# A change to a kernel

A Trainium2 kernel in Tile for eight cores. Each change is traced through the code before it is run; then its result is given, and at the end why.

## The inputs

From the reference program:

~~~python
kernel_name = 'mk_adaln_d1_jaxref_r8_700f6c'
~~~

The reference program's inputs, by name, type and shape, before any split over the cores:

~~~text
L0_attn_hidden_states: bfloat16 [4, 1024, 128]
L0_attn_Wqkv: bfloat16 [384, 128]
L0_attn_bqkv: bfloat16 [384]
L0_attn_Wd: bfloat16 [128, 128]
L0_attn_bd: bfloat16 [128]
L0_ffn_Wq: bfloat16 [512, 128]
L0_ffn_keys: bfloat16 [4, 128, 2, 64]
L0_ffn_down_embed: bfloat16 [2048, 128]
L0_ffn_up_embed: bfloat16 [2048, 128]
L0_ffn_Wg: bfloat16 [512, 128]
L0_ffn_Wu: bfloat16 [512, 128]
L0_ffn_Wd: bfloat16 [128, 512]
L0_c: bfloat16 [4, 128]
L0_wmod: bfloat16 [128, 768]
~~~

## The kernel

This version passes the check below.

~~~python
import math
import numpy as np
import ml_dtypes
import concourse.bass as bass
import concourse.tile as tile
from concourse import mybir
from concourse.kernels.custom_comms.mesh import tile_mesh_allgather_device, tile_mesh_alltoall_device
BF = mybir.dt.bfloat16
F32 = mybir.dt.float32
U32 = mybir.dt.uint32
Alu = mybir.AluOpType
Act = mybir.ActivationFunctionType
AX = mybir.AxisListType
GRP = [list(range(8))]
NF = 15
def input_shard_spec():
    return {}
def _consts():
    cols = {}
    parts = []
    pos = 0
    def put(name, arr):
        nonlocal pos
        a = np.zeros((128, arr.shape[1]), np.float32)
        a[: arr.shape[0]] = arr
        cols[name] = (pos, arr.shape[1])
        parts.append(a)
        pos += arr.shape[1]
    put("ident", np.eye(128))
    loc = np.arange(128) % 32
    put("maskL", (np.arange(32)[None] < loc[:, None]).astype(np.float32))
    put("bones", np.repeat(np.eye(4), 32, 0))
    put("eye32", (np.arange(32)[None] == loc[:, None]).astype(np.float32))
    put("iota", np.tile(np.arange(128, dtype=np.float32)[None], (128, 1)))
    put("oneB", np.stack([(np.arange(128) // 32 == b) for b in range(4)]).astype(np.float32))
    c14 = np.zeros((128, 4))
    c14[14::32, 2:4] = 1.0
    put("c14", c14)
    t = np.arange(1024, dtype=np.float32)
    C, S = np.cos(t), np.sin(t)
    Tq = np.zeros((128, 1024))
    Tk = np.zeros((128, 1024))
    sc = 8.0 ** -0.5
    for hh in range(4):
        o = 32 * hh
        Tq[o : o + 2] = C
        Tq[o + 2 : o + 8] = 1
        Tq[o + 8 : o + 10] = C
        Tq[o + 10] = -S
        Tq[o + 11] = S
        Tq[o + 12] = -S
        Tq[o + 13] = S
        Tk[o : o + 2] = C
        Tk[o + 2 : o + 8] = 1
        Tk[o + 8] = -S
        Tk[o + 9] = S
        Tk[o + 10 : o + 12] = C
        Tk[o + 12] = -S
        Tk[o + 13] = S
        Tk[o + 14] = 1
    put("Tq", Tq * sc)
    put("Tk", Tk)
    cb = np.concatenate(parts, 1)
    qf = list(range(8)) + [0, 1, 1, 0, 1, 0]
    kf = list(range(8)) + [1, 0, 0, 1, 1, 0]
    arr = np.zeros((2, 128, 576), np.float32)
    for half in range(2):
        for g in range(2):
            for hh in range(4):
                head = half * 8 + hh * 2 + g
                for f in range(14):
                    arr[half, head * 8 + qf[f], g * 128 + hh * 32 + f] = 1
                    arr[half, head * 8 + kf[f], 256 + g * 128 + hh * 32 + f] = 1
        for c in range(64):
            arr[half, half * 64 + c, 512 + c] = 1
    bf = ml_dtypes.bfloat16
    return cb.astype(bf), cols, arr.reshape(256, 576).astype(bf)
def kernel(tc, ins, outs):
    nc = tc.nc
    out = outs[0]
    x = ins["L0_attn_hidden_states"]
    cb_np, CC, arr_np = _consts()
    NCB = cb_np.shape[1]
    cbd = nc.inline_tensor(cb_np, name="cbtab")
    arrd = nc.inline_tensor(arr_np, name="arrtab")
    pid = nc.partition_id()
    bidx = pid // 2
    half = pid % 2
    def mm(o, l, r, start=True, stop=True, **k):
        return nc.tensor.matmul(o, l, r, start=start, stop=stop, skip_group_check=True, **k)
    sp_cm = tc.sbuf_pool(name="main", bufs=1)
    sp = sp_cm.__enter__()
    cb = sp.tile([128, NCB], BF, name="cb")
    arr = sp.tile([128, 576], BF, name="arr")
    wqkv = sp.tile([128, 3, 128], BF, name="wqkv")
    bqkv = sp.tile([128, 3], BF, name="bqkv")
    wmod = sp.tile([128, 768], BF, name="wmod")
    call = sp.tile([4, 128], BF, name="call")
    cown = sp.tile([128, 1], BF, name="cown")
    xres = sp.tile([128, 4, 128], BF, name="xres")
    wd_n = sp.tile([128, 128], BF, name="wd_n")
    bd = sp.tile([1, 128], BF, name="bd")
    rla = tc.sbuf_pool(name="rolla", bufs=2)
    ra = rla.__enter__()
    rl = tc.sbuf_pool(name="roll", bufs=2)
    rp = rl.__enter__()
    x_sb = rp.tile([128, 8, 128], BF, name="x_sb", tag="SW")
    xn = rp.tile([128, 8, 128], BF, name="xn", tag="SW")
    down_n = rp.tile([128, 16, 128], BF, name="down_n", tag="Q", bufs=1)
    stg = rp.tile([128, 32, 128], BF, name="stg", tag="Y", bufs=1)
    wq_n, keys_n, wg_n, wu_n, wdf_n = (stg[:, 4 * k : 4 * k + 4, :] for k in range(5))
    up_n = sp.tile([128, 16, 128], BF, name="up_n")
    def C(name, rows=128, a=0, n=None):
        p, w = CC[name]
        return cb[0:rows, p + a : p + a + (w if n is None else n)]
    c0 = CC["Tq"][0]
    nc.sync.dma_start(out=x_sb[:], in_=x[bass.ds(bidx, 1), :, :].rearrange("o (n p) d -> p (o n) d", p=128))
    nc.scalar.dma_start(out=cb[:, 0:c0], in_=cbd[:, 0:c0])
    nc.sync.dma_start(out=arr[:], in_=arrd[bass.ds(half * 128, 128), :])
    nc.scalar.dma_start(out=wqkv[:], in_=ins["L0_attn_Wqkv"].rearrange("(s p) d -> p s d", p=128))
    nc.sync.dma_start(out=cown[:], in_=ins["L0_c"][bass.ds(bidx, 1), :].rearrange("o p -> p o"))
    nc.scalar.dma_start(out=wmod[:], in_=ins["L0_wmod"][:, :])
    nc.sync.dma_start(out=bqkv[:], in_=ins["L0_attn_bqkv"].rearrange("(s p) -> p s", p=128))
    nc.scalar.dma_start(out=cb[:, c0:NCB], in_=cbd[:, c0:NCB])
    nc.sync.dma_start(out=call[:], in_=ins["L0_c"][:, :])
    nc.sync.dma_start(out=wd_n[:], in_=ins["L0_attn_Wd"][:, :])
    nc.sync.dma_start(out=bd[:], in_=ins["L0_attn_bd"].rearrange("(o d) -> o d", o=1))
    for t in range(4):
        nc.gpsimd.dma_start(out=xres[:, t, :], in_=x[:, bass.ds(pid * 32 + 256 * t, 32), :])
    wq = ins["L0_ffn_Wq"].rearrange("(p h n) d -> p n h d", p=2, h=4)
    nc.sync.dma_start(out=wq_n[0:64], in_=wq[0])
    nc.sync.dma_start(out=wq_n[64:128], in_=wq[1])
    nc.sync.dma_start(out=keys_n, in_=ins["L0_ffn_keys"].rearrange("h k p n -> k h (p n)"))
    nc.sync.dma_start(out=down_n[:], in_=ins["L0_ffn_down_embed"].rearrange("(a p) d -> p a d", p=128))
    nc.sync.dma_start(out=up_n[:], in_=ins["L0_ffn_up_embed"].rearrange("(a p) d -> p a d", p=128))
    nc.sync.dma_start(out=wg_n, in_=ins["L0_ffn_Wg"].rearrange("(a p) d -> p a d", p=128))
    nc.sync.dma_start(out=wu_n, in_=ins["L0_ffn_Wu"].rearrange("(a p) d -> p a d", p=128))
    nc.sync.dma_start(out=wdf_n, in_=ins["L0_ffn_Wd"].rearrange("d (n k) -> d n k", k=128))
    ident = C("ident")
    iota = C("iota")
    hT = sp.tile([128, 1024], BF, name="hT")
    QF = [sp.tile([128, 1024], BF, name=f"QF{g}") for g in range(2)]
    KF = [sp.tile([128, 1024], BF, name=f"KF{g}") for g in range(2)]
    AV = [sp.tile([128, 64], BF, name=f"AV{i}") for i in range(8)]
    Ep = sp.tile([128, 4, 8, 2, 32], BF, name="Ep")
    dInit = sp.tile([128, 8, 72], BF, name="dInit")
    ones = sp.tile([128, 1], BF, name="ones")
    nc.vector.memset(ones[:], 1.0)
    ones1 = sp.tile([1, 128], BF, name="ones1")
    nc.vector.memset(ones1[:], 1.0)
    nhalf = sp.tile([128, 8], F32, name="nhalf")
    nc.gpsimd.memset(nhalf[:], -0.5)
    send = [sp.tile([64, 8, 32], BF, name=f"send{t}") for t in range(4)]
    recv = [sp.tile([64, 8, 32], BF, name=f"recv{t}") for t in range(4)]
    modv = sp.tile([128, 2], F32, name="modv")
    MOD = sp.tile([128, 512], F32, name="MOD")
    wdT = sp.tile([64, 2, 128], BF, name="wdT")
    BIAS = sp.tile([128, 128], F32, name="BIAS")
    fl3 = lambda t: t.rearrange("p a b -> p (a b)")
    def silu_small(dst, src, shape, tagn):
        th = sp.tile(shape, F32, name="th" + tagn)
        nc.scalar.activation(th[:], src, Act.Tanh, scale=0.5)
        nc.vector.tensor_scalar(th[:], th[:], 1.0, 0.5, Alu.add, Alu.mult)
        nc.vector.tensor_tensor(dst, th[:], src, Alu.mult)
    pcm = tc.psum_pool(name="ps", bufs=1)
    pp = pcm.__enter__()
    state = {"att": True, "n": 0}
    def S4(nm="S"):
        return pp.tile([128, 4, 512], F32, name=nm, tag="S")
    def TF(nm="TF", shape=(128, 8, 64), dt=F32):
        return pp.tile(list(shape), dt, name=nm, tag="TF")
    def TU(nm="TU", shape=(128, 8, 32), dt=F32):
        return pp.tile(list(shape), dt, name=nm, tag="TU")
    def RAt(nm="RA", shape=(128, 128), dt=F32):
        return pp.tile(list(shape), dt, name=nm, tag="RA")
    def Wt(nm="w", shape=(128, 512), dt=F32):
        tag = "w"
        if not state["att"]:
            state["n"] += 1
            tag = ("w", "TF", "TU", "RA")[state["n"] % 4]
        return pp.tile(list(shape), dt, name=nm, tag=tag)
    scown = sp.tile([128, 1], BF, name="scown")
    st = sp.tile([128, 8, 6], F32, name="st")
    mv = sp.tile([128, 8, 2], F32, name="mv")
    rstd = sp.tile([128, 8], F32, name="rstd")
    WA = sp.tile([128, 576], BF, name="WA")
    BA = sp.tile([128, 4], F32, name="BA")
    prod = sp.tile([128, 2, 512], BF, name="prod")
    dE = sp.tile([128, 8, 8], F32, name="dE")
    Vs = sp.tile([128, 64, 8], F32, name="Vs")
    gate = {}
    def stats(c):
        ns = range(c * 4, c * 4 + 4)
        for n in ns:
            nc.vector.bn_stats(st[:, n, :], x_sb[:, n, :])
        for n in ns:
            nc.vector.bn_aggr(mv[:, n, :], st[:, n, :])
        r = slice(c * 4, c * 4 + 4)
        nc.vector.tensor_scalar(rstd[:, r], mv[:, r, 1], 1e-5, None, Alu.add)
        gate["pool"] = nc.gpsimd.tensor_tensor(rstd[:, r], rstd[:, r], nhalf[:, r], Alu.pow)
    stats(0)
    silu_small(scown[:], cown[:], [128, 1], "a")
    mps = TU("mps", (128, 2))
    mm(mps[:, 0:1], wmod[:, 0:128], scown[:])
    mm(mps[:, 1:2], wmod[:, 128:256], scown[:], start=False)
    nc.vector.tensor_copy(modv[:, 0:1], mps[:, 0:1])
    nc.vector.tensor_scalar(modv[:, 1:2], mps[:, 1:2], 1.0, None, Alu.add)
    wps = Wt("wps")
    mm(wps[:, 0:256], wqkv[:, 0, :], arr[:, 0:256])
    mm(wps[:, 256:512], wqkv[:, 1, :], arr[:, 256:512], start=False)
    nc.scalar.copy(WA[:, 0:512], wps[:])
    wps2 = Wt("wps2")
    mm(wps2[:, 0:64], wqkv[:, 2, :], arr[:, 512:576])
    nc.scalar.copy(WA[:, 512:576], wps2[:, 0:64])
    bps = RAt("bps")
    for o in range(4):
        mm(bps[:, o : o + 1], arr[:, o * 128 : o * 128 + 128], bqkv[:, o // 2 : o // 2 + 1], start=(o == 0))
    nc.vector.tensor_tensor(BA[:], bps[:, 0:4], C("c14"), Alu.add)
    stats(1)
    def lnorm(c):
        tp = (TF, TU)[c]("tp", (128, 512), BF)
        for n in range(c * 4, c * 4 + 4):
            gate["dve"] = nc.vector.tensor_scalar(xn[:, n, :], x_sb[:, n, :], mv[:, n, 0:1], rstd[:, n : n + 1], Alu.subtract, Alu.mult)
            gate["pe"] = nc.tensor.transpose(tp[:, (n % 4) * 128 : (n % 4) * 128 + 128], xn[:, n, :], ident)
        gate["act"] = nc.scalar.activation(hT[:, c * 512 : c * 512 + 512], tp[:], Act.Identity, bias=modv[:, 0:1], scale=modv[:, 1:2])
    def feats(c):
        cs = slice(c * 512, c * 512 + 512)
        fps = S4("fp")
        for g in range(2):
            for a, (F, T) in enumerate(((QF, "Tq"), (KF, "Tk"))):
                o = a * 2 + g
                fp = fps[:, o, :]
                mm(fp, WA[:, o * 128 : o * 128 + 128], hT[:, cs])
                if a == 0:
                    nc.vector.scalar_tensor_tensor(F[g][:, cs], fp, BA[:, o : o + 1], C(T)[:, cs], Alu.add, Alu.mult)
                else:
                    fa = rp.tile([128, 512], BF, name="fa")
                    nc.scalar.activation(fa[:], fp, Act.Identity, bias=BA[:, o : o + 1])
                    nc.vector.tensor_tensor(F[g][:, cs], fa[:], C(T)[:, cs], Alu.mult)
    def diagv(c):
        vp = TF("vp", (128, 4, 64))
        for n in range(4):
            mm(vp[:, n, :], hT[:, (c * 4 + n) * 128 : (c * 4 + n) * 128 + 128], WA[:, 512:576], start=(n == 0))
        dg = Wt("dg", (128, 32))
        for g in range(2):
            cs = slice(c * 512, c * 512 + 512)
            nc.vector.tensor_tensor(prod[:, g, :], QF[g][:, cs], KF[g][:, cs], Alu.mult)
            for i in range(4):
                k = i * 128
                mm(dg[:, i * 8 + g : i * 8 + 8 : 2], prod[:, g, k : k + 128], C("bones"), start=(g == 0 and i == 0))
        r = slice(c * 4, c * 4 + 4)
        nc.scalar.activation(fl3(dE[:, r, :]), dg[:], Act.Exp)
        nc.scalar.copy(fl3(Vs[:, c * 32 : c * 32 + 32, :]), fl3(vp[:]))
        nc.vector.tensor_tensor(
            dInit[:, r, 0:64].rearrange("p i (h c) -> p i h c", c=8),
            Vs[:, c * 32 : c * 32 + 32, :].rearrange("p (i h) c -> p i h c", i=4),
            dE[:, r, :].unsqueeze(3).to_broadcast([128, 4, 8, 8]),
            Alu.mult,
        )
    def packed(c):
        ep = S4("ep")
        for i in range(4):
            for g in range(2):
                for hh in range(4):
                    r = slice(32 * hh, 32 * hh + NF)
                    for s in range(4):
                        sl = slice((c * 4 + i) * 128 + 32 * s, (c * 4 + i) * 128 + 32 * s + 32)
                        o = (i * 2 + g) * 32
                        mm(ep[32 * s : 32 * s + 32, hh, o : o + 32], QF[g][r, sl], KF[g][r, sl], start=(i == 0 and g == 0))
        for hp in range(2):
            nc.scalar.activation(
                Ep[:, hp * 2 : hp * 2 + 2, c * 4 : c * 4 + 4].rearrange("p h b c d -> p h (b c d)"), ep[:, hp * 2 : hp * 2 + 2, 0:256], Act.Exp
            )
    ETs, TPs = {}, {}
    def scores(i):
        ETs[i] = ET = ra.tile([128, i + 1, 8, 128], BF, name=f"ET{i}", tag=f"ET{i % 4}", bufs=1)
        qs = slice(i * 128, i * 128 + 128)
        for j0 in range(0, i + 1, 4):
            nj = min(4, i + 1 - j0)
            for g in range(2):
                s4 = S4("s_")
                for jj in range(nj):
                    for hh in range(4):
                        r = slice(32 * hh, 32 * hh + NF)
                        js = slice((j0 + jj) * 128, (j0 + jj) * 128 + 128)
                        mm(s4[:, hh, jj * 128 : jj * 128 + 128], KF[g][r, js], QF[g][r, qs], start=(jj == 0))
                for hp in range(2):
                    h = hp * 4 + g
                    nc.scalar.activation(
                        ET[:, j0 : j0 + nj, h : h + 3 : 2, :].rearrange("p j a q -> p a j q"),
                        s4[:, hp * 2 : hp * 2 + 2, 0 : nj * 128].rearrange("p a (j q) -> p a j q", q=128),
                        Act.Exp,
                    )
                yield 1
    def tphase(i):
        ET = ETs[i]
        EpL = ra.tile([128, 4, 2, 32], BF, name="EpL")
        nc.gpsimd.tensor_tensor(
            EpL[:], Ep[:, :, i, :, :], C("maskL").unsqueeze(1).to_broadcast([128, 8, 32]).rearrange("p (a b) d -> p a b d", a=4), Alu.mult
        )
        dZ = ra.tile([128, 8], F32, name="dZ")
        nc.vector.reduce_sum(dZ[:], EpL[:].rearrange("p a b d -> p (a b) d"), axis=AX.X)
        nc.gpsimd.tensor_tensor(dInit[:, i, 64:72], dZ[:], dE[:, i, :], Alu.add)
        Z = TU("Z", (128, 8))
        mm(Z[:], ident, dInit[:, i, 64:72])
        for j in range(i):
            for h in range(8):
                mm(Z[:, h : h + 1], ET[:, j, h, :], ones[:, 0:1], start=False)
        for s in range(1, 4):
            for h in range(8):
                mm(Z[32 * s : 32 * s + 32, h : h + 1], ET[0 : 32 * s, i, h, 32 * s : 32 * s + 32], ones[0 : 32 * s, 0:1], start=False)
        yield 1
        Zi = ra.tile([128, 8], F32, name="Zi", bufs=3)
        nc.vector.reciprocal(Zi[:], Z[:])
        F = ra.tile([128, 8, 32], BF, name="F0")
        FT = ra.tile([128, 8, 32], BF, name="FT0")
        nc.gpsimd.tensor_tensor(F[:], EpL[:].rearrange("p a b d -> p (a b) d"), Zi[:].unsqueeze(2).to_broadcast([128, 8, 32]), Alu.mult)
        nc.vector.transpose(fl3(FT[:]), fl3(F[:]))
        FTT = ra.tile([128, 8, 64], BF, name="FTT1")
        nc.gpsimd.tensor_tensor(FTT[:, :, 32:64], FT[:], C("eye32").unsqueeze(1).to_broadcast([128, 8, 32]), Alu.add)
        NT, cur = FT, F
        for k in range(1, 6):
            lo, hi = (0 if k < 5 else 32), (32 if k == 1 else 64)
            pa = TF()
            for h in range(8):
                for s in range(4):
                    r = slice(32 * s, 32 * s + 32)
                    rhs = NT[r, h, :] if k == 1 else FTT[r, h, lo:hi]
                    mm(pa[r, h, lo:hi], cur[r, h, :], rhs, start=(h == 0))
            if k == 5:
                TT = ra.tile([128, 8, 32], BF, name="T5", bufs=3)
                nc.vector.tensor_tensor(TT[:], pa[:, :, 32:64], FTT[:, :, 32:64], Alu.add)
                break
            new = ra.tile([128, 8, 64], BF, name=f"FTT{k + 1}") if k > 1 else FTT
            nxt = ra.tile([128, 8, 32], BF, name=f"F{k}")
            nc.scalar.copy(new[:, :, 0:32], pa[:, :, 0:32])
            nc.vector.transpose(nxt[:], new[:, :, 0:32])
            if k > 1:
                nc.vector.tensor_tensor(new[:, :, 32:64], pa[:, :, 32:64], FTT[:, :, 32:64], Alu.add)
            FTT, cur = new, nxt
            yield 1
        TPs[i] = TT, Zi
        yield 1
    def chain(i):
        ET, (TT, Zi) = ETs[i], TPs[i]
        RA = RAt("RA", (128, 256))
        mm(RA[:, 0:64], ident, dInit[:, i, 0:64])
        for j in range(i):
            for h in range(8):
                mm(RA[:, h * 8 : h * 8 + 8], ET[:, j, h, :], AV[j][:, h * 8 : h * 8 + 8], start=False)
        for s in range(4):
            r = slice(32 * s, 32 * s + 32)
            if s:
                for h in range(8):
                    mm(RA[r, h * 8 : h * 8 + 8], ET[0 : 32 * s, i, h, 32 * s : 32 * s + 32], AV[i][0 : 32 * s, h * 8 : h * 8 + 8], start=False)
            R = ra.tile([128, 64], BF, name="R")
            nc.vector.tensor_tensor(
                R[r, :].rearrange("p (h c) -> p h c", c=8),
                RA[r, 0:64].rearrange("p (h c) -> p h c", c=8),
                Zi[r, :].unsqueeze(2).to_broadcast([32, 8, 8]),
                Alu.mult,
            )
            yield 1
            for h in range(8):
                mm(RA[r, 64 + h * 8 : 72 + h * 8], TT[r, h, :], R[r, h * 8 : h * 8 + 8], start=(h == 0))
            nc.vector.tensor_copy(AV[i][r, :], RA[r, 64:128])
            yield 1
        mm(RA[0:64, 128:256], AV[i][:], ident)
        nc.vector.tensor_copy(fl3(send[i // 2][:, (i % 2) * 4 : (i % 2) * 4 + 4, :]), RA[0:64, 128:256])
        if i % 2 == 1:
            tile_mesh_alltoall_device(tc, recv[i // 2][:], send[i // 2][:], replica_groups=GRP)
    def run(g):
        for _ in g:
            pass
    lnorm(0)
    feats(0)
    lnorm(1)
    packed(0)
    run(scores(0))
    diagv(0)
    run(tphase(0))
    keysT = sp.tile([128, 4, 128], BF, name="keysT")
    downT = sp.tile([128, 16, 128], BF, name="downT")
    wgT = sp.tile([128, 4, 128], BF, name="wgT")
    wuT = sp.tile([128, 4, 128], BF, name="wuT")
    wdfT = sp.tile([128, 4, 128], BF, name="wdfT")
    wdfull = sp.tile([128, 128], BF, name="wdfull")
    Wc = sp.tile([128, 1024], BF, name="Wc")
    bvb = sp.tile([128, 128], BF, name="bvb")
    xb = sp.tile([128, 4, 128], F32, name="xb")
    gaT, sbT, cbT, gbT = (MOD[:, k * 128 : k * 128 + 128] for k in range(4))
    def prep():
        sc4 = sp.tile([4, 128], F32, name="sc4")
        silu_small(sc4[:], call[:], [4, 128], "b")
        sc3 = sp.tile([4, 3, 128], BF, name="sc3")
        scr = sp.tile([4, 128], F32, name="scr")
        nc.vector.tensor_copy(sc3[:, 0, :], sc4[:])
        nc.vector.tensor_tensor(scr[:], sc4[:], sc3[:, 0, :], Alu.subtract)
        nc.vector.tensor_copy(sc3[:, 1, :], scr[:])
        nc.vector.tensor_tensor(scr[:], scr[:], sc3[:, 1, :], Alu.subtract)
        nc.vector.tensor_copy(sc3[:, 2, :], scr[:])
        tq = Wt("tq", (128, 3, 4), BF)
        for n in range(3):
            nc.tensor.transpose(tq[:, n, :], sc3[:, n, :], ident[0:4, 0:4])
        scT = sp.tile([128, 3, 4], BF, name="scT")
        nc.vector.tensor_copy(scT[:], tq[:])
        yield 1
        mods = sp.tile([4, 768], F32, name="mods")
        for c, (lo, hi) in enumerate(((0, 512), (512, 768))):
            m4 = Wt("m4")
            for n in range(3):
                mm(m4[0:4, 0 : hi - lo], scT[:, n, :], wmod[:, lo:hi], start=(n == 0), stop=(n == 2))
            nc.scalar.copy(mods[:, lo:hi], m4[0:4, 0 : hi - lo])
            yield 1
        mexp = sp.tile([4, 512], F32, name="mexp")
        mabs = sp.tile([4, 128], F32, name="mabs")
        sgn = sp.tile([4, 128], F32, name="sgn")
        for src, dst in ((256, 0), (640, 384)):
            nc.scalar.activation(mabs[:], mods[:, src : src + 128], Act.Abs)
            nc.gpsimd.tensor_scalar(sgn[:], mods[:, src : src + 128], 0.0, 2.0, Alu.is_ge, Alu.mult)
            nc.gpsimd.tensor_scalar(sgn[:], sgn[:], -1.0, None, Alu.add)
            nc.gpsimd.tensor_scalar(mabs[:], mabs[:], 0.25, None, Alu.max)
            nc.gpsimd.tensor_tensor(mexp[:, dst : dst + 128], sgn[:], mabs[:], Alu.mult)
        nc.gpsimd.tensor_copy(mexp[:, 128:256], mods[:, 384:512])
        nc.gpsimd.tensor_scalar(mexp[:, 256:384], mods[:, 512:640], 1.0, None, Alu.add)
        yield 3
        oneB = sp.tile([4, 128], F32, name="oneB")
        nc.gpsimd.tensor_copy(oneB[:], C("oneB", 4))
        me = Wt("me")
        mm(me[:], oneB[:], mexp[:])
        nc.scalar.copy(MOD[:], me[:])
        yield 1
        def tgrp(dst, srcs):
            t1 = Wt("t1", (128, 1024), BF)
            for n, sr in enumerate(srcs):
                nc.tensor.transpose(t1[:, n * 128 : n * 128 + 128], sr, ident)
            nc.scalar.copy(dst, t1[:, 0 : len(srcs) * 128])
        for a in range(4):
            tgrp(fl3(downT[:, a * 4 : a * 4 + 4, :]), [down_n[:, a * 4 + n, :] for n in range(4)])
            yield 1
        tgrp(fl3(keysT[:]), [keys_n[:, n, :] for n in range(4)])
        yield 1
        tgrp(fl3(wgT[:]), [wg_n[:, n, :] for n in range(4)])
        yield 1
        tgrp(fl3(wuT[:]), [wu_n[:, n, :] for n in range(4)])
        yield 1
        tgrp(fl3(wdfT[:]), [wdf_n[:, n, :] for n in range(4)])
        yield 1
        t1 = Wt("t1", (128, 1024), BF)
        nc.tensor.transpose(t1[:, 0:128], wd_n[:], ident)
        nc.tensor.transpose(t1[0:64, 128:256], wd_n[:, 0:64], ident)
        nc.tensor.transpose(t1[0:64, 256:384], wd_n[:, 64:128], ident)
        nc.scalar.copy(wdfull[:], t1[:, 0:128])
        nc.scalar.copy(fl3(wdT[:]), t1[0:64, 128:384])
        yield 1
        for p in range(2):
            wcp = Wt("wcp")
            for h in range(4):
                r = slice(64 * p, 64 * p + 64)
                mm(wcp[:, h * 128 : h * 128 + 128], wq_n[r, h, :], keysT[r, h, :], start=(h == 0))
            nc.scalar.copy(Wc[:, p * 512 : p * 512 + 512], wcp[:])
            yield 1
        nc.gpsimd.tensor_copy(bvb[:], bqkv[:, 2:3].to_broadcast([128, 128]))
        bp = Wt("bp")
        mm(bp[:, 0:128], bvb[:], wdfull[:], stop=False)
        mm(bp[:, 0:128], ones1[:], bd[:], start=False)
        nc.vector.tensor_tensor(BIAS[:], bp[:, 0:128], gaT, Alu.mult)
        nc.gpsimd.tensor_tensor(xb[:], xres[:], BIAS[:].unsqueeze(1).to_broadcast([128, 4, 128]), Alu.add)
        yield 1
    with tc.issue_after(gate["pool"].ins):
        iotaY = sp.tile([128, 128, 32], BF, name="iotaY")
        nc.gpsimd.tensor_copy(iotaY[:], iota.unsqueeze(2).to_broadcast([128, 128, 32]))
    def ffn(t):
        W = Wt
        tanh = t < 2
        xo = rp.tile([128, 128], F32, name="xo")
        rc = rp.tile([64, 2, 128], BF, name="rc")
        nc.gpsimd.tensor_copy(rc[:].rearrange("p h (b u) -> p h b u", u=32), recv[t][:].rearrange("p (b h) u -> p h b u", h=2))
        ap_ = W("ap_")
        for hf in range(2):
            mm(ap_[:, 0:128], rc[:, hf, :], wdT[:, hf, :], start=(hf == 0), stop=(hf == 1))
        nc.vector.tensor_tensor(xo[:], ap_[:, 0:128], gaT, Alu.mult)
        nc.vector.tensor_tensor(xo[:], xo[:], xb[:, t, :], Alu.add)
        st2 = rp.tile([128, 6], F32, name="st2")
        mv2 = rp.tile([128, 2], F32, name="mv2")
        rs2 = rp.tile([128, 1], F32, name="rs2")
        nc.vector.bn_stats(st2[:], xo[:])
        nc.vector.bn_aggr(mv2[:], st2[:])
        nc.vector.tensor_scalar(rs2[:], mv2[:, 1:2], 1e-5, None, Alu.add)
        nc.gpsimd.tensor_tensor(rs2[:], rs2[:], nhalf[:, 0:1], Alu.pow)
        hn = rp.tile([128, 128], F32, name="hn")
        nc.vector.tensor_scalar(hn[:], xo[:], mv2[:, 0:1], rs2[:], Alu.subtract, Alu.mult)
        nc.vector.tensor_tensor(hn[:], hn[:], cbT, Alu.mult)
        hb = rp.tile([128, 128], BF, name="hb")
        nc.vector.tensor_tensor(hb[:], hn[:], sbT, Alu.add)
        yield 4
        tps = W("tps", (128, 128), BF)
        nc.tensor.transpose(tps[:], hb[:], ident)
        h2 = rp.tile([128, 128], BF, name="h2")
        nc.vector.tensor_copy(h2[:], tps[:])
        yield 1
        vx = rp.tile([128, 8, 8], F32, name="vx")
        vi = rp.tile([128, 8, 8], U32, name="vi")
        for p in range(2):
            sim = W("sim")
            mm(sim[:], h2[:], Wc[:, p * 512 : p * 512 + 512])
            for q in range(4):
                nc.vector.max(vx[:, p * 4 + q, :], sim[:, q * 128 : q * 128 + 128])
            for q in range(4):
                nc.vector.max_index(vi[:, p * 4 + q, :], vx[:, p * 4 + q, :], sim[:, q * 128 : q * 128 + 128])
            yield 2
        vf = rp.tile([128, 8, 8], F32, name="vf")
        nc.gpsimd.tensor_copy(vf[:], vi[:])
        cand = rp.tile([128, 4, 8, 8], F32, name="cand")
        nc.vector.tensor_tensor(
            cand[:], vx[:, 0:4, :].unsqueeze(3).to_broadcast([128, 4, 8, 8]), vx[:, 4:8, :].unsqueeze(2).to_broadcast([128, 4, 8, 8]), Alu.add
        )
        top = rp.tile([128, 4, 8], F32, name="top")
        pk = rp.tile([128, 4, 8], U32, name="pk")
        for h in range(4):
            nc.vector.max(top[:, h, :], cand[:, h].rearrange("p a b -> p (a b)"))
        for h in range(4):
            nc.vector.max_index(pk[:, h, :], top[:, h, :], cand[:, h].rearrange("p a b -> p (a b)"))
        ij = rp.tile([128, 2, 32], U32, name="ij")
        pkf = pk[:].rearrange("p a b -> p (a b)")
        nc.vector.tensor_scalar(ij[:, 0], pkf, 3, None, Alu.logical_shift_right)
        nc.vector.tensor_scalar(ij[:, 1], pkf, 7, None, Alu.bitwise_and)
        ijf = rp.tile([128, 2, 32], F32, name="ijf")
        nc.gpsimd.tensor_copy(ijf[:], ij[:])
        oh = rp.tile([128, 64, 8], F32, name="oh")
        nc.vector.tensor_tensor(
            oh[:], fl3(ijf[:]).unsqueeze(2).to_broadcast([128, 64, 8]), iota[:, 0:8].unsqueeze(1).to_broadcast([128, 64, 8]), Alu.is_equal
        )
        nc.gpsimd.tensor_tensor(
            oh[:].rearrange("p (a k) i -> p a k i", a=8),
            oh[:].rearrange("p (a k) i -> p a k i", a=8),
            vf[:].unsqueeze(2).to_broadcast([128, 8, 8, 8]),
            Alu.mult,
        )
        pe = rp.tile([128, 4, 8], F32, name="pe")
        nc.vector.tensor_tensor(pe[:], top[:], top[:, :, 0:1].to_broadcast([128, 4, 8]), Alu.subtract)
        nc.scalar.activation(pe[:], pe[:], Act.Exp)
        ps = rp.tile([128, 4], F32, name="psm")
        nc.vector.reduce_sum(ps[:], pe[:], axis=AX.X)
        nc.vector.reciprocal(ps[:], ps[:])
        if tanh:
            nc.vector.tensor_scalar(ps[:], ps[:], 0.5, None, Alu.mult)
        VV = rp.tile([128, 3, 4, 8], BF, name="VV")
        nc.vector.tensor_tensor(VV[:, 2], pe[:], ps[:].unsqueeze(2).to_broadcast([128, 4, 8]), Alu.mult)
        ixy = rp.tile([128, 2, 32], F32, name="ixy")
        nc.vector.reduce_sum(fl3(ixy[:]), oh[:], axis=AX.X)
        big = rp.tile([128, 32], F32, name="big")
        nc.vector.tensor_scalar(big[:], ixy[:, 0], 16.0, 127.0, Alu.is_ge, Alu.mult)
        vfl = VV[:].rearrange("p a b c -> p a (b c)")
        nc.vector.tensor_tensor(vfl[:, 1], big[:], ixy[:, 1], Alu.max)
        nc.vector.tensor_scalar(vfl[:, 0], ixy[:, 0], 15.0, None, Alu.min)
        SW = rp.tile([128, 128, 16], BF, name="SW")
        for a in range(4):
            w_ = W("w_")
            for n in range(4):
                mm(w_[:, n * 128 : n * 128 + 128], downT[:, a * 4 + n, :], h2[:], start=(n == 0))
            swv = SW[:, :, a * 4 : a * 4 + 4].rearrange("p t x -> p x t")
            wv = w_[:].rearrange("p (b t) -> p b t", t=128)
            if tanh:
                th = rp.tile([128, 4, 128], BF, name="th")
                nc.scalar.activation(fl3(th[:]), w_[:], Act.Tanh, scale=0.5)
                nc.vector.scalar_tensor_tensor(swv, th[:], 1.0, wv, Alu.add, Alu.mult)
            else:
                nc.scalar.activation(swv, wv, Act.Silu)
            yield 1
        mg = W("mg")
        for n in range(4):
            mm(mg[:, n * 128 : n * 128 + 128], wgT[:, n, :], h2[:], start=(n == 0))
        sgt = rp.tile([128, 512], F32, name="sgt", bufs=1)
        if tanh:
            nc.scalar.activation(sgt[:], mg[:], Act.Tanh, scale=0.5)
            nc.vector.scalar_tensor_tensor(sgt[:], sgt[:], 1.0, mg[:], Alu.add, Alu.mult)
        else:
            nc.scalar.activation(sgt[:], mg[:], Act.Silu)
        yield 1
        mu = W("mu")
        for n in range(4):
            mm(mu[:, n * 128 : n * 128 + 128], wuT[:, n, :], h2[:], start=(n == 0))
        am = rp.tile([128, 4, 128], BF, name="am")
        nc.vector.scalar_tensor_tensor(fl3(am[:]), sgt[:], 0.5 if tanh else 1.0, mu[:], Alu.mult, Alu.mult)
        yield 1
        vt = W("vt")
        for t4 in range(4):
            for v in range(3):
                mm(vt[32 * t4 : 32 * t4 + 32, v * 32 : v * 32 + 32], vfl[:, v], ident[:, 32 * t4 : 32 * t4 + 32], start=(v == 0))
        vts = rp.tile([128, 3, 32], BF, name="vts")
        nc.vector.tensor_copy(fl3(vts[:]), vt[:, 0:96])
        X = rp.tile([128, 16, 32], BF, name="X")
        nc.vector.tensor_tensor(X[:], iotaY[:, 0:16, :], vts[:, 0].unsqueeze(1).to_broadcast([128, 16, 32]), Alu.is_equal)
        nc.vector.tensor_tensor(X[:], X[:], vts[:, 2].unsqueeze(1).to_broadcast([128, 16, 32]), Alu.mult)
        Y = rp.tile([128, 128, 32], BF, name="Y", bufs=1)
        for c in range(4):
            cs = slice(c * 32, c * 32 + 32)
            nc.vector.tensor_tensor(Y[:, cs, :], iotaY[:, cs, :], vts[:, 1].unsqueeze(1).to_broadcast([128, 32, 32]), Alu.is_equal)
        yield 4
        Q = rp.tile([128, 16, 128], BF, name="Q", bufs=1)
        for t4 in range(4):
            r = slice(32 * t4, 32 * t4 + 32)
            if state["att"]:
                G = W("G", (128, 32, 16))
            else:
                if t4 == 0:
                    g4 = S4("G4")
                G = g4[:, t4, :].rearrange("p (q x) -> p q x", x=16)
            for q in range(32):
                mm(G[:, q, :], Y[r, :, q], X[r, :, q], start=(q == 0))
            nc.vector.tensor_tensor(Q[:, :, r].rearrange("p x t -> p t x"), G[:, :, :], SW[:, r, :], Alu.mult)
            yield 1
        o_ = W("o_")
        for n in range(4):
            mm(o_[:, 0:128], am[:, n, :], wdfT[:, n, :], start=(n == 0), stop=False)
        for n in range(16):
            mm(o_[:, 0:128], Q[:, n, :], up_n[:, n, :], start=False, stop=(n == 15))
        fo = rp.tile([128, 128], F32, name="fo")
        nc.vector.tensor_tensor(fo[:], o_[:, 0:128], gbT, Alu.mult)
        ob = rp.tile([128, 128], BF, name="ob")
        nc.vector.tensor_tensor(ob[:], fo[:], xo[:], Alu.add)
        every = rp.tile([128, 8, 128], BF, name="every")
        tile_mesh_allgather_device(tc, every[:], ob[:], "R p f -> S p R f", replica_groups=GRP)
        for b in range(4):
            nc.sync.dma_start(out=out[b, 256 * t : 256 * t + 256, :].rearrange("(r u) d -> u r d", u=32), in_=every[32 * b : 32 * b + 32, :, :])
        yield 1
    class Lane:
        def __init__(self, gens):
            self.q, self.w = list(gens), 0
        def step(self):
            if self.w > 1:
                self.w -= 1
                return
            while self.q:
                try:
                    self.w = next(self.q[0])
                    return
                except StopIteration:
                    self.q.pop(0)
        def finish(self):
            while self.q:
                self.w = 0
                self.step()
    run(prep())
    feats(1)
    run(scores(1))
    run(tphase(1))
    packed(1)
    diagv(1)
    run(scores(2))
    with tc.manual_schedule(engines={mybir.EngineType.PE}):
        back = []
        tl, sl = Lane([]), Lane([])
        n = 0
        for i in range(8):
            if i + 2 < 8:
                tl.q.append(tphase(i + 2))
            if i + 3 < 8:
                sl.q.append(scores(i + 3))
            for _ in chain(i):
                n += 1
                tl.step()
                if n % 2 or i > 2:
                    sl.step()
                for l in back:
                    l.step()
            while i + 1 < 8 and i + 1 not in TPs:
                tl.step()
                sl.step()
            if i in (1, 3, 5):
                lane = Lane([ffn(i // 2)])
                lane.w = 4
                back.append(lane)
    state["att"] = False
    for l in back:
        l.finish()
    run(ffn(3))
    for cm in (pcm, rl, rla, sp_cm):
        cm.__exit__(None, None, None)
~~~

## The check

Each version is built for the chip and then run in the instruction-level simulator with its race detector on. The run must end, and the outputs must be finite and agree with the reference within bounds. A version can fail by a data race, a semaphore race, a deadlock, NaN or inf, wrong values, a read of memory that it has not written, or a refusal by the build. The simulator fills memory that was never written with NaN and refuses most reads of bytes that still belong to an earlier tile. Tile gives a tile its slot at its first write; tiles of one tag take their slots in the order in which the code first writes them, while other ready work may be reordered; a deadlock over slots is found when the kernel is built.

## Change 1, to the kernel above

~~~diff
--- before.py
+++ after.py
@@ -271,7 +271,7 @@
             nc.scalar.activation(
                 Ep[:, hp * 2 : hp * 2 + 2, c * 4 : c * 4 + 4].rearrange("p h b c d -> p h (b c d)"), ep[:, hp * 2 : hp * 2 + 2, 0:256], Act.Exp
             )
-    ETs, TPs = {}, {}
+    ETs, TPs, done = {}, {}, set()
     def scores(i):
         ETs[i] = ET = ra.tile([128, i + 1, 8, 128], BF, name=f"ET{i}", tag=f"ET{i % 4}", bufs=1)
         qs = slice(i * 128, i * 128 + 128)
@@ -284,16 +284,17 @@
                         r = slice(32 * hh, 32 * hh + NF)
                         js = slice((j0 + jj) * 128, (j0 + jj) * 128 + 128)
                         mm(s4[:, hh, jj * 128 : jj * 128 + 128], KF[g][r, js], QF[g][r, qs], start=(jj == 0))
-                for hp in range(2):
-                    h = hp * 4 + g
+                for hh in range(4):
                     nc.scalar.activation(
-                        ET[:, j0 : j0 + nj, h : h + 3 : 2, :].rearrange("p j a q -> p a j q"),
-                        s4[:, hp * 2 : hp * 2 + 2, 0 : nj * 128].rearrange("p a (j q) -> p a j q", q=128),
-                        Act.Exp,
+                        ET[:, j0 : j0 + nj, hh * 2 + g, :], s4[:, hh, 0 : nj * 128].rearrange("p (j q) -> p j q", q=128), Act.Exp
                     )
                 yield 1
+        done.add(i)
     def tphase(i):
+        while i not in done:
+            yield 1
         ET = ETs[i]
+        PT = (TF, TU)[i % 2]
         EpL = ra.tile([128, 4, 2, 32], BF, name="EpL")
         nc.gpsimd.tensor_tensor(
             EpL[:], Ep[:, :, i, :, :], C("maskL").unsqueeze(1).to_broadcast([128, 8, 32]).rearrange("p (a b) d -> p a b d", a=4), Alu.mult
@@ -301,7 +302,7 @@
         dZ = ra.tile([128, 8], F32, name="dZ")
         nc.vector.reduce_sum(dZ[:], EpL[:].rearrange("p a b d -> p (a b) d"), axis=AX.X)
         nc.gpsimd.tensor_tensor(dInit[:, i, 64:72], dZ[:], dE[:, i, :], Alu.add)
-        Z = TU("Z", (128, 8))
+        Z = PT("Z", (128, 8))
         mm(Z[:], ident, dInit[:, i, 64:72])
         for j in range(i):
             for h in range(8):
@@ -309,7 +310,7 @@
         for s in range(1, 4):
             for h in range(8):
                 mm(Z[32 * s : 32 * s + 32, h : h + 1], ET[0 : 32 * s, i, h, 32 * s : 32 * s + 32], ones[0 : 32 * s, 0:1], start=False)
-        yield 1
+        yield 2
         Zi = ra.tile([128, 8], F32, name="Zi", bufs=3)
         nc.vector.reciprocal(Zi[:], Z[:])
         F = ra.tile([128, 8, 32], BF, name="F0")
@@ -321,7 +322,7 @@
         NT, cur = FT, F
         for k in range(1, 6):
             lo, hi = (0 if k < 5 else 32), (32 if k == 1 else 64)
-            pa = TF()
+            pa = PT("pa", (128, 8, 64))
             for h in range(8):
                 for s in range(4):
                     r = slice(32 * s, 32 * s + 32)
@@ -338,7 +339,7 @@
             if k > 1:
                 nc.vector.tensor_tensor(new[:, :, 32:64], pa[:, :, 32:64], FTT[:, :, 32:64], Alu.add)
             FTT, cur = new, nxt
-            yield 1
+            yield 2
         TPs[i] = TT, Zi
         yield 1
     def chain(i):
@@ -651,22 +652,22 @@
     run(scores(2))
     with tc.manual_schedule(engines={mybir.EngineType.PE}):
         back = []
-        tl, sl = Lane([]), Lane([])
-        n = 0
+        tl = [Lane([]), Lane([])]
+        tl[0].q.append(tphase(2))
+        sl = Lane([])
         for i in range(8):
-            if i + 2 < 8:
-                tl.q.append(tphase(i + 2))
             if i + 3 < 8:
                 sl.q.append(scores(i + 3))
+                tl[(i + 3) % 2].q.append(tphase(i + 3))
             for _ in chain(i):
-                n += 1
-                tl.step()
-                if n % 2 or i > 2:
-                    sl.step()
+                tl[0].step()
+                tl[1].step()
+                sl.step()
                 for l in back:
                     l.step()
             while i + 1 < 8 and i + 1 not in TPs:
-                tl.step()
+                tl[0].step()
+                tl[1].step()
                 sl.step()
             if i in (1, 3, 5):
                 lane = Lane([ffn(i // 2)])
~~~

### Trace

**Step 1. The hunks in order.**
- `ETs, TPs, done = {}, {}, set()`: adds a build-time set; no memory is touched.
- `scores`: two `Exp` activations per `g`, each over two banks of tag `S`, become four, each over one bank. `done.add(i)` runs when the generator is exhausted.
- `tphase` head: spins with `yield 1` until `i in done`, then sets `PT = (TF, TU)[i % 2]`.
- `Z` moves from tag `TU` to `PT`, and `pa` from `TF` to `PT` with shape (128, 8, 64) F32.
- The yields after the Z matmuls and after k = 1 to 4 become `yield 2`.
- Main loop: one `tl` lane becomes two, by parity. `tphase(i + 3)` is queued during `chain(i)`, where `tphase(i + 2)` was queued before. `sl` steps on every trip.

**Step 2. Are the four activations equal to the two?**
Old: `h = hp * 4 + g`, slice `h : h + 3 : 2`, so for hp=0, g=0 heads 0 and 2 come from banks 0 and 1. For hp=1, heads 4 and 6 come from banks 2 and 3. New: `hh * 2 + g` gives 0, 2, 4, 6 from banks 0 to 3. For g=1 both give 1, 3, 5, 7. The shapes are [128, nj, 128] on both sides. The values are the same, and ScalarE may read PSUM and write bf16 to SBUF. This closes.

**Step 3. Does PSUM still fit, and is the TU tile wide enough?**
`pa` takes 8 × 64 × 4 = 2048 bytes, which is one bank. TU tiles are padded to a bank, and `lnorm(1)` already takes (128, 512) BF there. The total is S 4 + TF 1 + TU 1 + RA 1 + w 1 = 8 banks. Indexing `pa[r, h, lo:hi]` matches the shape, and `Z` is (128, 8) on either tag. Closed by the bank count.

**Step 4. Does `tphase(i)` in the straight-line part spin for ever?**
`run(scores(0))` exhausts its generator, so `done` holds 0 before `run(tphase(0))`. The same holds for 1. `run(scores(2))` puts 2 in the set before the loop. Inside the loop, the `while ... not in TPs` loop steps `sl` as well, so a spinning phase ends. No endless Python loop arises.

**Step 5. ET slots.**
`scores(i + 3)` uses tag `ET{(i+3) % 4}` with `bufs=1`. At i=1, `scores(4)` takes the slot of ET0, and `chain(0)` was written in full before it. At i=0, ET3 is the first of its tag. `tphase(3)` reads `ETs[3]` only after `done`. No trouble here.

**Step 6. Tiles that outlive their phase: Zi and T5.**
`Zi = ra.tile([128, 8], F32, name="Zi", bufs=3)` and `TT = ra.tile(..., name="T5", bufs=3)` are read by `chain(i)` up to its s=3 part. The old loop allowed phase i+2 during chain i: Zi of i, i+1, i+2, so three slots. The new loop queues phase i+3 during chain i, which could ask for a fourth. The question is whether phase 3 reaches its `Zi` write before `chain(0)` has made its last read of Zi0.

**Step 7. The trips of i = 0 by hand.**
`chain(0)` yields eight times: after `R` (odd) and after the `AV` copy (even), for s = 0 to 3. Trip n runs after yield n. Zi0 and Zi1 exist already, from `run(tphase(0))` and `run(tphase(1))`.
- Trip 1: tl[0] writes Z(2) and yields 2; tl[1] spins, as 3 is not in `done`; sl writes `scores(3)` g=0 (nj=4, one j0).
- Trip 2: tl[0] counts w from 2 to 1; tl[1] spins; sl writes g=1.
- Trip 3: tl[0] writes Zi2, the third slot, and k=1; tl[1] spins; sl resumes, `done.add(3)`, and the generator ends.
- Trip 4: tl[0] counts down; tl[1] starts `tphase(3)`, writes Z(3) on TU and yields 2.
- Trip 5: tl[0] writes k=2; tl[1] counts w to 1.
- Trip 6: tl[0] counts down; tl[1] writes `nc.vector.reciprocal(Zi[:], Z[:])`, which is Zi3, then F0, FT0, FTT1 and the k=1 matmuls into `pa`.

Trip 6 follows the `AV` copy of s=2. The s=3 part of `chain(0)` is not yet written. It holds `mm(RA[r, ...], ET[0 : 96, 0, h, 96:128], ...)` and the `R` multiply that reads `Zi[96:128]` of Zi0.

**Step 8. Which slot can Zi3 take?**
The three slots hold Zi0, Zi1 and Zi2. Zi1 is read by `chain(1)` and Zi2 by `chain(2)`, both later still. Zi0 is the earliest to be freed, and only after the s=3 `R` multiply. VectorE work is not under the manual schedule, so its order alone would let `R` go ahead of the reciprocal. The cycle must be sought on the PE.

**Step 9. The PE order.**
The loop stands in `with tc.manual_schedule(engines={mybir.EngineType.PE})`. The name and the hand-built interleaving show that PE instructions keep the written order; its code is not printed. Written order at trips 6 and 7:
1. k=1 matmuls of `tphase(3)`: `mm(pa[r, h, lo:hi], cur[r, h, :], rhs, ...)` with `cur` = F0(3) and `rhs` = FT0(3).
2. s=3 matmuls of `chain(0)` into `RA[96:128]`.

The dependencies are as follows. (1) needs F0(3), made by the GpSimd multiply that reads Zi3. Zi3 needs the slot of Zi0. That slot needs the s=3 `R` multiply. `R` reads `RA[r, 0:64]`, which the matmuls of (2) write. (2) stands behind (1) on the PE. The cycle is closed: k=1 → F0 → Zi3 → release of Zi0 → R(s=3) → RA(s=3) → behind k=1.

**Step 10. Can the cycle be escaped?**
The Trainium skill's PSUM page says matmuls start and complete in program order, so the chip offers no escape once the order is fixed. No spare slot exists, since the diff leaves `bufs=3` on `Zi`. The changed yields of 2 delay phase 3, but trip 6 already counts them. Had the first Zi3 write come at trip 7 or later, `R(s=3)` would have been written before it; at trip 6 it is one trip too early.

**Step 11. Remaining places.**
TU is now shared only by odd phases until `state["att"]` is False, and TF by even phases; each lane runs its phases in sequence, so the single slots pass on in order. F0, FT0, FTT and EpL have `bufs=2` and two lanes, one each. `every`, `send` and `recv` are unchanged. No race or stale read shows up here, since Tile orders slot reuse.

**Step 12. Weighing.**
One fault is found, and it is a fixed property of the written order: a fourth live `Zi` against three slots, with the PE held in written order. It is met while slots are scheduled at build time, ahead of any value. The forecast is a deadlock over slots. The remaining doubt is only whether the manual schedule really holds the PE in written order.

Verdict before the run: it deadlocks (chance of passing: 4 in 100).

### Result

The version deadlocked.

~~~text
concourse.bass_interp.DeadlockException: Deadlock detected!
Tile EpL_2380 (needed by I-2381, InstTensorTensor from kernel.py::299) is waiting for a slot of tag 'EpL' (without tag= or offset=, a tile's tag is its name) of pool 'rolla' (bufs=2); all of that tag's slots are held by EpL_1418, EpL_1940.
Tile Zi_1530 (needed by I-1531, InstReciprocal from kernel.py::315) is waiting for a slot of tag 'Zi' (without tag= or offset=, a tile's tag is its name) of pool 'rolla' (bufs=3); all of that tag's slots are held by Zi_1365, Zi_468, Zi_872.
If the tiles on a line above must be live at the same time, raise bufs= for their tag or give some of them another tag.
Core 0, ins I-1534, InstTensorTensor from kernel.py::318 deadlocked waiting for instruction I-1531, InstReciprocal from kernel.py::315 to complete in instruction I-1534
Core 0, ins I-1535, InstStreamTranspose from kernel.py::319 deadlocked waiting for instruction I-1534, InstTensorTensor from kernel.py::318 to complete in instruction I-1535
Core 0, ins I-1537, InstTensorTensor from kernel.py::321 deadlocked waiting for instruction I-1535, InstStreamTranspose from kernel.py::319 to complete in instruction I-1537
Core 0, ins I-1539, InstMatmult from kernel.py::90 deadlocked waiting for instruction I-1535, InstStreamTranspose from kernel.py::319 to complete in instruction I-1539
Core 0, ins I-1539, InstMatmult from kernel.py::90 deadlocked waiting for instruction I-1534, InstTensorTensor from kernel.py::318 to complete in instruction I-1539
Core 0, ins I-1540, InstMatmult from kernel.py::90 deadlocked waiting for instruction I-1535, InstStreamTranspose from kernel.py::319 to complete in instruction I-1540
Core 0, ins I-1540, InstMatmult from kernel.py::90 deadlocked waiting for instruction I-1534, InstTensorTensor from kernel.py::318 to complete in instruction I-1540
Core 0, ins I-1540, InstMatmult from kernel.py::90 deadlocked waiting for instruction I-1539, InstMatmult from kernel.py::90 to start in instruction I-1540
[cut]
~~~

## Trying a fix

Steps 7 to 9 found it. Zi_1530 of I-1531 is Zi3; its holders Zi_468, Zi_872 and Zi_1365 are Zi0, Zi1 and Zi2. I-1534 is F0, and I-1539 starts the k=1 matmuls. EpL_2380 likely waits behind this, a consequence. The message is cut.

~~~diff
--- before.py
+++ after.py
@@ -312,5 +312,5 @@
                 mm(Z[32 * s : 32 * s + 32, h : h + 1], ET[0 : 32 * s, i, h, 32 * s : 32 * s + 32], ones[0 : 32 * s, 0:1], start=False)
         yield 2
-        Zi = ra.tile([128, 8], F32, name="Zi", bufs=3)
+        Zi = ra.tile([128, 8], F32, name="Zi", bufs=4)
         nc.vector.reciprocal(Zi[:], Z[:])
         F = ra.tile([128, 8, 32], BF, name="F0")
~~~

A fourth slot lets Zi3 be written at trip 6 beside Zi0, Zi1 and Zi2. The extra slot is 32 bytes of data per partition. T5 keeps three: T5(3) comes at trip 14 in chain(1), T5(4) at trip 24 after the last T5(2) matmul. EpL and F0 pass between lanes in order. A second hidden cycle is the remaining risk, and it looks small. Chance of passing: 88 in 100.

The patched version passed the check.

The run confirms the cure: with `bufs=4` on `Zi` the build and the simulated run end correctly (the patched version was not run on a chip), so `EpL` and `T5` need no further slot here. The printed part of the deadlock message does not show the leg from the release of Zi0 through `R` and `RA` back to PE; that leg is read from the code. The patch keeps the whole change and gives up only one small slot. `yield 3` before `Zi` would be another place, untested, at the price of some overlap.

## Why change 1 failed

The rule, from the code and the message: a tag needs a slot for every tile that must be alive at once in the written order, where an engine is held to that order, earlier work on that engine waits for the slot, and its release needs later work on it. Before the change only phase i+2 ran beside `chain(i)`, so three slots of `Zi` sufficed.

On a chip. The build stops while the instructions are being ordered, so no program exists and nothing reaches a chip.

The trace in hindsight. The forecast was right, and by the right cause. Steps 7 to 9 decided it, and the recount from `Lane.step` holds. Step 11 is loose in one place: its "only" for TU and TF holds from the main loop on, since `mps`, `lnorm` and `diagv` take those tags earlier; nothing in the result turns on it.

Step 9 rested on a guess about `manual_schedule`, whose code is not printed. The result fits it: a matmul in the message waits for the one before it to start. Step 11 passed EpL; its wait in the message follows from the Zi wait, and the patched version keeps its two slots.

To carry over. When a change lets a producer phase run further ahead of its consumer, recount each tag whose tiles the consumer reads late, stepping the lanes by hand. With an engine held in written order, a missing slot that earlier work on that engine waits for, and whose release needs later work on it, is a deadlock.
